# A change to a kernel

A Trainium2 kernel in raw Bass. Each change is traced through the code before it is run; then its result is given, and at the end why.

## The inputs

From the reference program:

~~~python
kernel_name = 'mk_xattn_ffn_d1_seqx_r8_e0f634'
~~~

The reference program's inputs, by name, type and shape:

~~~text
x: float32 [128, 64, 128]
ctx_1024: float32 [128, 64, 128]
mask_BxS2_bf0: bool [128, 64]
L0_xattn_Wq: float32 [128, 1024]
L0_xattn_Wk: float32 [128, 1024]
L0_xattn_Wv: float32 [128, 1024]
L0_xattn_Wo: float32 [1024, 128]
L0_xattn_bo: float32 [128]
L0_ffn_w_gate: float32 [512, 128]
L0_ffn_w_up: float32 [512, 128]
L0_ffn_w_down: float32 [128, 512]
~~~

## The kernel

This version passes the check below. Parts that the changes do not touch are left out, as marked.

~~~python
import math
from contextlib import ExitStack
import numpy as np
import concourse.bass as bass
from concourse import mybir
F32 = mybir.dt.float32
F32R = mybir.dt.float32r
BF16 = mybir.dt.bfloat16
U8 = mybir.dt.uint8
# ... lines 10 to 15 stand in the diff
EPS_LN = 1e-5
EPS_Q = 1e-5
QMAX = 127.0
def build(nc, x, ctx, mask, wq, wk, wv, wo, bo, w_gate, w_up, w_down, ident, causal, chooser, out):
    B, S, D = x.shape
    INNER = wq.shape[1]
    DH = 64
    H = INNER // DH
    HP = H // 2
    F = w_gate.shape[0]
    FB = F // P
    PAIRS = B * S // P
    TILES = PAIRS
    QB = 4
    R = P // QB
    QUADS = B // QB
    GP = 4
    GROUPS = PAIRS // GP
    BANK = 512
# ... lines 35 to 40 left out
    with ExitStack() as es:
        sb = lambda name, shape, dt=F32: es.enter_context(nc.sbuf_tensor(name, shape, dt))
        sem = lambda name: es.enter_context(nc.semaphore(name))
        ps = lambda name, n: es.enter_context(nc.psum_tensor(name, [P, n * BANK], F32))
        ps_up = ps("ps_up", 2)
        ps_low = ps("ps_low", 1)
        ps_kv = ps("ps_kv", 1)
        ps_a = ps("ps_a", 1)
        ps_b = ps("ps_b", 1)
        ps_g = ps("ps_g", 1)
        ps_u = ps("ps_u", 1)
        banks = [ps_up[:, 0:BANK], ps_up[:, BANK:], ps_low[:, :], ps_kv[:, :],
                 ps_a[:, :], ps_b[:, :], ps_g[:, :], ps_u[:, :]]
        id_sb = sb("id_sb", [P, P])
        causal_sb = sb("causal_sb", [P, S + R])
# ... lines 56 to 63 stand in the diff
        wd_t = sb("wd_t", [P, FB, D], BF16)
        ws = sb("ws", [P, 3])
        ws_rec = sb("ws_rec", [P, 3])
# ... lines 67 to 69 left out
        bias_up = sb("bias_up", [P, QUADS, S])
# ... lines 71 to 73 left out
        ctx_in = [sb(f"ctx_in{i}", [P, GP, D]) for i in range(2)]
        x_in = [sb(f"x_in{i}", [P, GP, D]) for i in range(2)]
        x_res = [sb(f"x_res{i}", [P, GP, D]) for i in range(2)]
        xn = [sb(f"xn{i}", [P, GP, D]) for i in range(2)]
# ... lines 78 to 91 stand in the diff
        row_sum = sb("row_sum", [P, 2, H])
        row_rec = sb("row_rec", [P, 2, H])
        st1, mv1, ve1, rs1 = sb("st1", [P, 2, 6]), sb("mv1", [P, 2, 2]), sb("ve1", [P, 2]), sb("rs1", [P, 2])
        st2, mv2, ve2, rs2 = sb("st2", [P, 2, 6]), sb("mv2", [P, 2, 2]), sb("ve2", [P, 2]), sb("rs2", [P, 2])
        xn2 = sb("xn2", [P, 2, D])
        xq = sb("xq", [P, 2, D])
# ... lines 98 to 101 left out
        hid = sb("hid", [P, 2, F])
        hid_b = sb("hid_b", [P, 2, F], BF16)
        hid_t = sb("hid_t", [P, 2, FB, P], BF16)
        amax3, clip3, rec3, qs3 = (sb(n, [P, 2]) for n in ("amax3", "clip3", "rec3", "qs3"))
        scratch = kp[1][:, :, :].rearrange("p a b -> p (a b)")
        cut = lambda i, n=1024: scratch[:, i * 1024:i * 1024 + n]
# ... lines 108 to 114 stand in the diff
        spare = kp[0][0:QB, :, :].rearrange("p a b -> p (a b)")
        mask_bf = spare[:, 2048:3072].bitcast(BF16)
        mask_u8 = spare[:, 4096:4608].bitcast(U8)
        choose_f = sb("choose_f", [QB, P])
        choose = sb("choose", [QB, P], BF16)
        wqkv_in = [sem(f"w{n}_in") for n in "kqv"]
        wo_in, ffn_in, id_in, mask_in, small_in, bo_in = (sem(n) for n in (
            "wo_in", "ffn_in", "id_in", "mask_in", "small_in", "bo_in"))
        ctx_loaded = [sem(f"ctx_loaded{i}") for i in range(2)]
# ... lines 124 to 137 stand in the diff
        ctxt_ready, xnt_ready, k_ready, v_ready, scores_ready = (sem(n) for n in (
            "ctxt_ready", "xnt_ready", "k_ready", "v_ready", "scores_ready"))
        pt_ready, attn_ready, xqt_ready, gate_ready, up_ready, ht_moved, down_ready = (sem(n) for n in (
            "pt_ready", "attn_ready", "xqt_ready", "gate_ready", "up_ready", "ht_moved", "down_ready"))
# ... lines 142 to 148 stand in the diff
            "x1_done", "ln2_step", "xq_ready", "h_step", "x2_done"))
        latesum_done, late_added = sem("latesum_done"), sem("late_added")
        shifted, normed, rstd1_done, rstd2_done, xres_ready, hb_ready, laterep_done = (sem(n) for n in (
            "shifted", "normed", "rstd1_done", "rstd2_done", "xres_ready", "hb_ready", "laterep_done"))
        HEADS_BY_PARITY = [*range(0, H, 2), *range(1, H, 2)]
        SUM_STEPS, LN1_STEPS, LN2_STEPS, H_STEPS = 4, 5, 12, 10
        V_UNITS = K_UNITS = 8
        N_BANK = (6, 7, 5, 3)
        live = lambda n, back=0: 0 <= n - back < QUADS
        makes_k = lambda n: live(n) and n // 2 + 1 < GROUPS
# ... lines 159 to 164 left out
        def _(sp):
            sp.dma_start(mask_u8.rearrange("b (n j) -> b n j", j=S),
                         mask.rearrange("(n b) j -> b n j", b=QB)).then_inc(mask_in, 16)
            sp.dma_start(causal_sb[:], causal).then_inc(small_in, 16)
            sp.dma_start(choose_f[:], chooser).then_inc(small_in, 16)
            sp.dma_start(id_sb[:], ident).then_inc(id_in, 16)
            for w, src in enumerate((wk, wq, wv)):
                sp.dma_start(w_raw[w], src).then_inc(wqkv_in[w], 16)
            def load_x(dst, g, done):
                for q in range(GP):
                    sp.dma_start(dst[:, q, :], tile_rows(x, GP * g + q)).then_inc(done, 16)
            load_x(x_in[0], 0, x_loaded[0])
            sp.dma_start(ctx_in[0][:], ctx_g[0]).then_inc(ctx_loaded[0], 16)
# ... lines 178 to 180 left out
            sp.dma_start(f_raw[:, 2, :], w_down).then_inc(ffn_in, 16)
            sp.dma_start(wo_sb, wo.rearrange("(a p) e -> p a e", p=P)).then_inc(wo_in, 16)
            sp.dma_start(bo_sb[:], bo.rearrange("(o d) -> o d", o=1).broadcast_to([P, D])).then_inc(bo_in, 16)
            load_x(x_res[0], 0, xres_loaded[0])
            load_x(x_in[1], 1, x_loaded[1])
            sp.dma_start(ctx_in[1][:], ctx_g[1]).then_inc(ctx_loaded[1], 16)
            def load_inputs(g):
                sp.wait_ge(xn_ready, GP * (g - 2) + GP)
# ... lines 189 to 205 stand in the diff
                sp.dma_start(tile_rows(out, k), x1[g % 2][:, k % GP, :]).then_inc(stored[g % 2], 16)
            load_inputs(2)
            for n in PERIODS:
                g, r = n // 2, n % 2
                if live(n, 2):
                    for c in range(2):
                        sp.wait_ge(hb_ready, 2 * (n - 2) + c + 1)
                        if live(n, 3):
                            sp.wait_ge(down_ready, n - 2)
                        sp.dma_start_transpose(hid_t[:, c, :, :], hid_b[:, c, :]).then_inc(ht_moved, 16)
# ... lines 216 to 226 stand in the diff
                    for c in range(2):
                        store(2 * (n - 2) + c)
            for i in range(2):
                sp.wait_ge(stored[i], 16 * GP * (GROUPS // 2))
        @block.tensor
        def _(pe):
            mm = nc.tensor.matmul
# ... lines 234 to 237 left out
            def transpose_ctx(par, dst):
                for k in range(GP):
                    t = nc.tensor.transpose(dst[:, k * P:(k + 1) * P], ctx_in[par][:, k, :], id_sb[:])
                t.then_inc(ctxt_ready, 1)
# ... lines 242 to 258 left out
            pe.wait_ge(ctx_loaded[0], 16)
# ... lines 260 to 262 left out
            for par in range(2):
                r = slice(DH * par, DH * par + DH)
                for half in range(2):
                    for k in range(4):
                        a = 4 * half + k
                        t = mm(banks[2 * par + half][:, k * P:(k + 1) * P], w_t[0][r, a, :], w_t[1][r, a, :],
                               start=True, stop=True)
                    t.then_inc(m_ready, 1)
            def k_unit(h, par, dst):
                hi, lo = m_hi[:, h % 2, h // 2, :], m_lo[:, h % 2, h // 2, :]
# ... lines 273 to 286 stand in the diff
                elif n == 3:
                    pe.wait_ge(m_lo_done, 2)
                if n == 4:
                    pe.wait_ge(wt_evac, 6)
                    pe.wait_ge(xn_ready, GP)
                    transpose_x(0, ps_a)
                if n == 8:
                    pe.wait_ge(absum_done, 3)
                    pe.wait_ge(const_set, 3)
                    mm(ps_low[:, 0:3], ones_sb, f_sum, start=True, stop=True).then_inc(mean_ready, 1)
                if n >= 4:
                    pe.wait_ge(k_evac, n - 3)
                k_unit(h, 0, banks[(6, 7, 0, 1)[n % 4]])
            def rest_of_setup():
                def transpose_ternary(w, dst):
                    pe.wait_ge(tern_step, 3 * w + 3)
                    for k in range(4):
                        t = nc.tensor.transpose(dst[:, k * P:(k + 1) * P], tern[w][:, k * P:(k + 1) * P], id_sb[:])
                    t.then_inc(tern_t, 1)
                pe.wait_ge(wo_in, 16)
                pe.wait_ge(k_evac, H)
                pe.wait_ge(m_lo_done, 4)
                for par in range(2):
                    r = slice(DH * par, DH * par + DH)
                    for half in range(2):
                        for k in range(4):
                            a = 2 * k + half
                            t = mm(banks[N_BANK[2 * par + half]][:, k * P:(k + 1) * P], w_t[2][r, a, :], wo_sb[r, a, :],
                                   start=True, stop=True)
                        t.then_inc(n_ready, 1)
                pe.wait_ge(xnt_evac, 1)
# ... lines 318 to 326 stand in the diff
            def fill(n, i):
                if i >= fills(n):
                    return
                if i == 0:
                    pe.wait_ge(biased, 2 * n + 1)
                elif i == 2:
                    pe.wait_ge(biased, 2 * n + 2)
                elif i >= 4:
# ... lines 335 to 344 stand in the diff
                    k_unit(8 * (n % 2) + i - V_UNITS, (n // 2 + 1) % 2, banks[i % 4])
            def wait_copied(n, i):
                if i < V_UNITS:
                    pe.wait_ge(v_evac, V_UNITS * n + i + 1)
                else:
                    pe.wait_ge(k_evac, H + K_UNITS * n + i - V_UNITS + 1)
# ... lines 351 to 370 stand in the diff
                for r in range(QB):
                    rows = slice((2 * r0 + 1) * P + r * R, (2 * r0 + 1) * P + r * R + R)
                    key = (r0 * QB + r) * S
                    t = mm(ps_low[r * R:(r + 1) * R, :], xn_t[par][:, rows],
                           kp[par][:, :, key:key + R], start=True, stop=True)
# ... lines 376 to 395 stand in the diff
                if not makes_k(n):
                    return
                if n >= 2:
                    pe.wait_ge(h_step, H_STEPS * (n - 2) + 4)
                if n == 0:
# ... lines 401 to 406 stand in the diff
                else:
                    pe.wait_ge(xn_ready, GP * (g + 2))
                    transpose_x((g + 1) % 2, ps_u)
            def down(n):
                pe.wait_ge(ht_moved, 32 * n + 32)
                for c in range(2):
                    for k in range(FB):
                        t = mm(ps_b[:, c * D:(c + 1) * D], hid_t[:, c, k, :], wd_t[:, k, :], start=(k == 0), stop=(k == FB - 1))
# ... lines 415 to 421 stand in the diff
                   start=True, stop=True).then_inc(late_ready, 1)
            def transpose_xq(n):
                for c in range(2):
                    pe.wait_ge(xq_ready, 2 * n + c + 1)
                    t = nc.tensor.transpose(ps_a[:, (2 + c) * D:(3 + c) * D], xq[:, c, :], id_sb[:])
                t.then_inc(xqt_ready, 1)
            def gate_up(n, c):
                if c == 0:
                    pe.wait_ge(xqt_evac, n + 1)
                    if n == 0:
                        pe.wait_ge(tern_evac, 3)
                    if n:
                        pe.wait_ge(h_step, H_STEPS * (n - 1) + 4)
                else:
                    pe.wait_ge(h_step, H_STEPS * n + 1)
                mm(ps_g[:, :], xq_t[:, c, :], wg_t[:], start=True, stop=True).then_inc(gate_ready, 1)
                if c == 0:
# ... lines 439 to 451 stand in the diff
                    if live(n, 2):
                        pe.wait_ge(x2_done, 2 * (n - 2) + 2)
# ... lines 454 to 461 stand in the diff
                    scores(n)
                if n == 0:
                    rest_of_setup()
                if live(n, 1):
# ... lines 466 to 500 stand in the diff
        def _(act):
            copy = lambda dst, src, **kw: nc.scalar.activation(dst, src, ACT.Copy, **kw)
            flat = lambda t: t.rearrange("p a d -> p (a d)")
# ... lines 504 to 509 stand in the diff
                    copy(flat(w_t[w][:, 4 * half:4 * half + 4, :]), banks[2 * w + half]).then_inc(wt_evac, 1)
            take_weights(0)
            take_weights(1)
            take_ctx(0, ps_g)
            take_weights(2)
            for k in range(4):
                act.wait_ge(m_ready, k + 1)
                copy(flat(m_hi[:, k // 2, 4 * (k % 2):4 * (k % 2) + 4, :]), banks[k], scale=SCALE).then_inc(m_hi_done, 1)
            def take_x(g, src):
                act.wait_ge(xnt_ready, g + 1)
                copy(xn_t[g % 2][:], src[:, :]).then_inc(xnt_evac, 1)
            def take_k(par, h, n, bank):
                act.wait_ge(k_ready, n)
                copy(kp[par][:, h, :], banks[bank]).then_inc(k_evac, 1)
# ... lines 524 to 527 left out
            def exponential(n, c):
                act.wait_ge(shifted, 2 * n + c + 1)
                t = (prob_up, prob_low)[c]
                nc.scalar.activation(t[:], t[:], ACT.Exp).then_inc(exp_done, 1)
            def rest_of_setup():
                def take_ternary(w, dst, src):
                    act.wait_ge(tern_t, w + 1)
# ... lines 535 to 541 stand in the diff
                take_ternary(1, wu_t[:, :], ps_u[:, :])
                take_ternary(2, flat(wd_t[:, :, :]), ps_a[:, :])
            def take(n, i):
                if i >= fills(n):
# ... lines 546 to 556 stand in the diff
            def take_turn(n):
                if makes_k(n):
                    if n % 2 == 0:
                        take_ctx(n // 2 + 1, ps_u)
                    else:
                        take_x(n // 2 + 1, ps_u)
            def round_hid(n, c):
                act.wait_ge(h_step, H_STEPS * n + 9)
                copy(hid[:, c, :], hid[:, c, :], scale=qs3[:, c:c + 1], bias=ROUND).then_inc(hq_ready, 1)
            def take_xq(n):
                act.wait_ge(xqt_ready, n + 1)
                copy(xq_t[:, :, :].rearrange("p c i -> p (c i)"), ps_a[:, 2 * D:4 * D], bias=-ROUND).then_inc(xqt_evac, 1)
            def tanh(n, c):
                act.wait_ge(gate_ready, 2 * n + c + 1)
                act.wait_ge(ln2_step, LN2_STEPS * n + 11)
                nc.scalar.activation(gated[:, c, :], ps_g[:, :], ACT.Tanh, scale=g_half[:, c:c + 1]).then_inc(tanh_done, 1)
            def take_probs(n, part):
                act.wait_ge(pt_ready, 3 * n + part + 1)
                copy(flat(prob_t[:, 4 * part:4 * part + 4, :]), ps_b[:, :]).then_inc(pt_evac, 1)
            for n in PERIODS:
                if n == 0:
                    rest_of_setup()
                if live(n, 2):
                    round_hid(n - 2, 0)
                    round_hid(n - 2, 1)
                take(n, 0)
# ... lines 583 to 615 stand in the diff
        def _(dve):
            v = nc.vector
            v.memset(ones_sb, 1.0).then_inc(const_set, 1)
            v.memset(neg_half[:], -0.5).then_inc(const_set, 1)
            v.memset(neg_round[:], -ROUND).then_inc(const_set, 1)
            flat = lambda t: t.rearrange("p a d -> p (a d)")
# ... lines 622 to 626 left out
            for k in range(4):
# ... lines 628 to 630 left out
                v.scalar_tensor_tensor(bias_up[:, quads, :], masked, -FLT_MAX,
                                       causal_sb[:, 0:S].rearrange("p (o j) -> p o j", o=1).broadcast_to([P, n_bank, S]),
                                       ALU.mult, ALU.min).then_inc(bias_done, 1)
                v.scalar_tensor_tensor(bias_low[:, quads, :], masked[:, :, 0:R], -FLT_MAX,
                                       causal_sb[:, S:].rearrange("p (o j) -> p o j", o=1).broadcast_to([P, n_bank, R]),
                                       ALU.mult, ALU.min).then_inc(bias_done, 1)
            def ln1_stats(m):
                g = m // 2
                if m % 2 == 0:
                    dve.wait_ge(x_loaded[g % 2], 16 * GP * (g // 2 + 1))
# ... lines 641 to 646 left out
                v.tensor_scalar(ve1[:], mv1[:, :, 1], EPS_LN, None, ALU.add).then_inc(ln1_step, 1)
            def ln1_apply(m):
                g = m // 2
                dve.wait_ge(rstd1_done, m + 1)
                for c in range(2):
                    q = 2 * (m % 2) + c
                    v.tensor_scalar(xn[g % 2][:, q, :], x_in[g % 2][:, q, :], mv1[:, c, 0:1], rs1[:, c:c + 1],
                                    ALU.subtract, ALU.mult).then_inc(xn_ready, 1)
            def split_ctx(g, src):
                dve.wait_ge(ctxt_evac, g + 1)
                v.tensor_tensor(ct_lo[g % 2][:], src[:, :], ct_hi[g % 2][:].bitcast(F32), ALU.subtract).then_inc(ctlo_ready, 1)
                v.tensor_reduce(late_sum[g % 2][:], src.rearrange("p (b j) -> p b j", j=S)[:, :, R:], AX,
                                ALU.add).then_inc(latesum_done, 1)
            def low_part(dst, src, hi, factor, done):
                v.scalar_tensor_tensor(flat(dst), src, factor, flat(hi).bitcast(F32),
                                       ALU.mult, ALU.subtract).then_inc(done, 1)
            def m_low(k):
                dve.wait_ge(m_hi_done, k + 1)
                half = slice(4 * (k % 2), 4 * (k % 2) + 4)
                low_part(m_lo[:, k // 2, half, :], banks[k], m_hi[:, k // 2, half, :], SCALE, m_lo_done)
            ln1_stats(0)
            ln1_apply(0)
            split_ctx(0, ps_g)
            ln1_stats(1)
            m_low(0)
            ln1_apply(1)
            for k in range(1, 4):
                m_low(k)
            dve.wait_ge(ffn_in, 48)
            for w in range(3):
                v.tensor_reduce(f_sum[:, w:w + 1], f_raw[:, w, :], AX, ALU.add,
                                apply_absolute_value=True).then_inc(absum_done, 1)
            dve.wait_ge(mean_ready, 1)
            v.tensor_scalar(ws[:], ps_low[:, 0:3], 1.0 / (F * D), EPS_Q, ALU.mult, ALU.max).then_inc(mean_done, 1)
            dve.wait_ge(mean_done, 1)
            v.reciprocal(ws_rec[:], ws[:]).then_inc(mean_done, 1)
            v.tensor_scalar(ws_half[:], ws[:, 0:1], 0.5, None, ALU.mult).then_inc(mean_done, 1)
            dve.wait_ge(mean_done, 3)
            for w in range(3):
                v.tensor_scalar(tern[w], f_raw[:, w, :], ws_rec[:, w:w + 1], ROUND,
                                ALU.mult, ALU.add).then_inc(tern_step, 1)
                dve.wait_ge(tern_step, 3 * w + 1)
                v.tensor_scalar(tern[w], tern[w], ROUND, 1.0, ALU.subtract, ALU.min).then_inc(tern_step, 1)
                dve.wait_ge(tern_step, 3 * w + 2)
                v.tensor_scalar(tern[w], tern[w], -1.0, None, ALU.max).then_inc(tern_step, 1)
            dve.wait_ge(bias_done, 8)
            v.tensor_reduce(bias_top[:], bias_low[:], AX, ALU.max).then_inc(unseen_step, 1)
# ... lines 694 to 717 stand in the diff
                dve.wait_ge(sum_step, SUM_STEPS * n + 3)
                v.reciprocal(row_rec[:, :, :], row_sum[:, :, :]).then_inc(sum_step, 1)
            def first_residual(n):
                g, cols = n // 2, slice(2 * (n % 2), 2 * (n % 2) + 2)
                x1_n = x1[g % 2][:, cols, :]
                if g >= 2:
                    dve.wait_ge(stored[g % 2], 16 * GP * (g // 2))
                dve.wait_ge(attn_ready, n + 1)
                dve.wait_ge(late_added, n + 1)
                v.tensor_tensor(x1_n, ps_a[:, 0:2 * D].rearrange("p (c d) -> p c d", d=D), x_res[g % 2][:, cols, :],
                                ALU.add).then_inc(x1_done, 1)
# ... lines 729 to 735 left out
                v.tensor_scalar(ve2[:], mv2[:, :, 1], EPS_LN, None, ALU.add).then_inc(ln2_step, 1)
# ... lines 737 to 767 left out
            def scale_hid(n):
# ... lines 769 to 774 left out
                dve.wait_ge(h_step, f + 6)
                v.tensor_scalar(clip3[:], clip3[:], EPS_Q, None, ALU.max).then_inc(h_step, 1)
                dve.wait_ge(h_step, f + 7)
                v.reciprocal(rec3[:], clip3[:]).then_inc(h_step, 1)
                dve.wait_ge(h_step, f + 8)
                v.scalar_tensor_tensor(qs3[:], rec3[:], QMAX, h_scale[:], ALU.mult, ALU.mult).then_inc(h_step, 1)
                v.tensor_scalar(o_scale[:], clip3[:], ws[:, 2:3], 1.0 / QMAX, ALU.mult, ALU.mult).then_inc(h_step, 1)
            def second_residual(n):
                dve.wait_ge(down_ready, n + 1)
                dve.wait_ge(h_step, H_STEPS * n + 10)
                for c in range(2):
                    o = x1[n // 2 % 2][:, 2 * (n % 2) + c, :]
                    v.scalar_tensor_tensor(o, ps_b[:, c * D:(c + 1) * D], o_scale[:, c:c + 1], o,
                                           ALU.mult, ALU.add).then_inc(x2_done, 1)
            def add_late(n):
# ... lines 790 to 792 left out
                dve.wait_ge(xres_ready, g + 1)
                v.scalar_tensor_tensor(o, ps_b[:, 2 * D:3 * D], unseen[:, n:n + 1], o, ALU.mult, ALU.add).then_inc(late_added, 1)
# ... lines 795 to 802 stand in the diff
                if pairs:
                    ln1_stats(pairs[0])
                if live(n, 1):
                    quantise_x(n - 1)
                if makes_k(n) and n % 2 == 0:
                    split_ctx(n // 2 + 1, ps_u)
                if live(n):
                    sum_rows(n, 0)
                    sum_rows(n, 1)
                    invert_sums(n)
                if live(n, 2):
# ... lines 814 to 827 left out
        def _(pool):
            p = nc.gpsimd
            def rstd(dst, src, done):
                p.tensor_tensor(dst[:], src[:], neg_half[:], ALU.pow).then_inc(done, 1)
# ... lines 832 to 836 left out
            def spread_late(g):
# ... lines 838 to 840 left out
                p.tensor_copy(late_rep[:], late_sum[g % 2][:].rearrange("p (b o) -> p b o", o=1)
                              .broadcast_to([P, 2 * QB, R])).then_inc(laterep_done, 1)
# ... lines 843 to 845 left out
            def rows(t, heads, keys):
                return t.rearrange("p (h o) -> p h o", o=1).broadcast_to([P, heads, keys])
# ... lines 848 to 853 left out
            for n in PERIODS:
                g = n // 2
                if live(n, 2):
                    for c in range(2):
                        pool.wait_ge(hq_ready, 2 * (n - 2) + c + 1)
                        if n > 2:
# ... lines 860 to 869 stand in the diff
                for m in ln1_pairs(n)[0:1]:
                    rstd1(m)
# ... lines 872 to 880 stand in the diff
                if n % 2 == 1 and makes_k(n):
                    residual(g + 1)
                    spread_late(g + 1)
_INS = ["x", "ctx_1024", "mask_BxS2_bf0", "L0_xattn_Wq", "L0_xattn_Wk", "L0_xattn_Wv", "L0_xattn_Wo",
        "L0_xattn_bo", "L0_ffn_w_gate", "L0_ffn_w_up", "L0_ffn_w_down"]
# ... lines 886 to 892 stand in the diff
        arrays[f"in_{name}"] = a
    S = inputs["x"].shape[1]
    R = S // 2
    i, j = np.arange(P)[:, None] % R, np.arange(S)[None, :]
# ... lines 897 to 905 left out
~~~

## The check

Each version is built for the chip and then run in the instruction-level simulator with its race detector on. The run must end, and the outputs must be finite and agree with the reference within bounds. A version can fail by a data race, a semaphore race, a deadlock, NaN or inf, wrong values, a read of memory that it has not written, or a refusal by the build. The simulator fills memory that was never written with NaN and refuses most reads of bytes that still belong to an earlier tile. The race detector takes semaphore waits and drains, with what follows from them, as order. Queue order serves between TensorE's matmuls and transposes, except in the row-tile case below; on another engine it does not order a compute instruction's write after an earlier compute instruction's read, whatever the distance. It also counts as data races, when nothing orders them, two engines on one PSUM bank and 32-partition quadrant, reads included; two matmuls from different row tiles of one tiling mode into one bank and quadrant; and two Pool instructions in which different Q7 cores both read or both write the same 16 partitions, the cores being counted from each operand's start partition. A wait on an engine's compute instruction covers its earlier compute instructions. Most reads of SBUF or PSUM bytes last written under another tensor's name are refused, padding included.

## Change 1, to the kernel above

~~~diff
--- before.py
+++ after.py
@@ -10,6 +10,7 @@
 ALU = mybir.AluOpType
 ACT = mybir.ActivationFunctionType
 AX = mybir.AxisListType.X
+AXY = mybir.AxisListType.XY
 P = 128
 FLT_MAX = float(np.finfo(np.float32).max)
 ROUND = 1.5 * 2.0**23
@@ -56,8 +57,7 @@
         bo_sb = sb("bo_sb", [P, D])
         m_hi = sb("m_hi", [P, 2, HP, D], F32R)
         m_lo = sb("m_lo", [P, 2, HP, D], F32R)
-        n_hi = sb("n_hi", [P, 2, HP, D], F32R)
-        n_lo = sb("n_lo", [P, 2, HP, D], F32R)
+        n_w = sb("n_w", [P, 2, HP, D])
         n_sum = sb("n_sum", [P, D])
         wg_t = sb("wg_t", [P, F], BF16)
         wu_t = sb("wu_t", [P, F], BF16)
@@ -78,14 +78,13 @@
         xn_t = [sb(f"xn_t{i}", [P, GP * P]) for i in range(2)]
         ct_hi = [sb(f"ct_hi{i}", [P, GP * P], F32R) for i in range(2)]
         ct_lo = [sb(f"ct_lo{i}", [P, GP * P], F32R) for i in range(2)]
+        ct = [sb(f"ct{i}", [P, GP * P]) for i in range(2)]
         late_sum = [sb(f"late_sum{i}", [P, 2 * GP]) for i in range(2)]
         late_rep = sb("late_rep", [P, 2 * QB, R])
         kp = [sb(f"kp{i}", [P, H, GP * P]) for i in range(2)]
         x1 = [sb(f"x1_{i}", [P, GP, D]) for i in range(2)]
-        v_rows = [sb(f"v_rows{i}", [P, HP, D]) for i in range(4)]
-        vp = [sb(f"vp{i}", [P, 2, HP, D]) for i in range(2)]
-        vq = [sb(f"vq{i}", [P, 2, QB, D]) for i in range(2)]
-        prob_up = sb("prob_up", [P, H, S])
+        vp = sb("vp", [P, QB, 2, QB, D])
+        prob_up = sb("prob_up", [P, 2, H, R])
         prob_low = sb("prob_low", [P, H, R])
         prob_t = sb("prob_t", [P, HP + QB, P])
         row_max = [sb(f"row_max{i}", [P, H]) for i in range(2)]
@@ -108,7 +107,7 @@
         w_raw = [cut(0), cut(1), cut(2)]
         w_t = [cut(3 + i).rearrange("p (a d) -> p a d", d=D) for i in range(3)]
         wo_sb = cut(6).rearrange("p (a d) -> p a d", d=D)
-        f_raw = vp[1][:, :, :, :].rearrange("p b a e -> p (b a e)")[:, 0:3 * F].rearrange("p (w f) -> p w f", w=3)
+        f_raw = vp[:, :, :, :, :].rearrange("p b c a e -> p (b c a e)")[:, 0:3 * F].rearrange("p (w f) -> p w f", w=3)
         tern = [hid[:, 0, :], hid[:, 1, :], gated[:, 1, :]]
         ones_sb = xn2[:, 0, :]
         f_sum = row_sum[:, 0, 0:3]
@@ -124,14 +123,12 @@
         x_loaded = [sem(f"x_loaded{i}") for i in range(2)]
         xres_loaded = [sem(f"xres_loaded{i}") for i in range(2)]
         stored = [sem(f"stored{i}") for i in range(2)]
-        vp_moved = [sem(f"vp_moved{i}") for i in range(4)]
-        vq_moved = [sem(f"vq_moved{i}") for i in range(4)]
         const_set, absum_done, mean_ready, mean_done, tern_step = (sem(n) for n in (
             "const_set", "absum_done", "mean_ready", "mean_done", "tern_step"))
         wt_ready, wt_evac, tern_t, tern_evac = (sem(n) for n in (
             "wt_ready", "wt_evac", "tern_t", "tern_evac"))
-        m_ready, m_hi_done, m_lo_done, n_ready, n_hi_done, n_lo_done = (sem(n) for n in (
-            "m_ready", "m_hi_done", "m_lo_done", "n_ready", "n_hi_done", "n_lo_done"))
+        m_ready, m_hi_done, m_lo_done, n_ready, n_done = (sem(n) for n in (
+            "m_ready", "m_hi_done", "m_lo_done", "n_ready", "n_done"))
         nsum_ready, nsum_done = sem("nsum_ready"), sem("nsum_done")
         mask_step, maskrow_ready, bias_done, unseen_step = (sem(n) for n in (
             "mask_step", "maskrow_ready", "bias_done", "unseen_step"))
@@ -142,7 +139,7 @@
         late_ready = sem("late_ready")
         ctxt_evac, xnt_evac, k_evac, v_evac, pt_evac, xqt_evac, exp_done, tanh_done = (sem(n) for n in (
             "ctxt_evac", "xnt_evac", "k_evac", "v_evac", "pt_evac", "xqt_evac", "exp_done", "tanh_done"))
-        hq_ready = sem("hq_ready")
+        hq_ready, ct_evac = sem("hq_ready"), sem("ct_evac")
         ctlo_ready, biased, max_done, sum_step, ln1_step, xn_ready = (sem(n) for n in (
             "ctlo_ready", "biased", "max_done", "sum_step", "ln1_step", "xn_ready"))
         x1_done, ln2_step, xq_ready, h_step, x2_done = (sem(n) for n in (
@@ -189,17 +186,6 @@
                 load_x(x_in[g % 2], g, x_loaded[g % 2])
                 sp.wait_ge(ctxt_ready, g - 1)
                 sp.dma_start(ctx_in[g % 2][:], ctx_g[g]).then_inc(ctx_loaded[g % 2], 16)
-            def move_v(n, i):
-                c, h2 = i // 2, i % 2
-                sp.wait_ge(v_evac, V_UNITS * n + 2 * i + 2)
-                for b in range(2):
-                    sp.dma_start(vp[c][h2 * S:(h2 + 1) * S, b, :, :],
-                                 v_rows[i][b * S:(b + 1) * S, :, :]).then_inc(vp_moved[i], 16)
-                for a2 in range(2):
-                    h4 = 2 * a2 + h2
-                    for b in range(2):
-                        sp.dma_start(vq[c][h4 * R:(h4 + 1) * R, b, :, :],
-                                     v_rows[i][b * S:b * S + R, QB * a2:QB * a2 + QB, :]).then_inc(vq_moved[i], 16)
             def store(k):
                 sp.wait_ge(x2_done, k + 1)
                 g = k // GP
@@ -216,11 +202,6 @@
                 if makes_k(n) and r == 1:
                     sp.wait_ge(x1_done, 2 * g)
                     load_x(x_res[(g + 1) % 2], g + 1, xres_loaded[(g + 1) % 2])
-                if live(n):
-                    if n:
-                        sp.wait_ge(attn_ready, n)
-                    for i in range(4):
-                        move_v(n, i)
                 if live(n) and r == 1 and g + 3 < GROUPS:
                     load_inputs(g + 3)
                 if live(n, 2):
@@ -273,14 +254,16 @@
                 mm(dst, hi, ct_hi[par][:], start=True, stop=False)
                 mm(dst, hi, ct_lo[par][:], start=False, stop=False)
                 mm(dst, lo, ct_hi[par][:], start=False, stop=True).then_inc(k_ready, 1)
-            def v_unit(p, u, dst):
-                h2, half = u // 2, u % 2
-                hi, lo = (w[:, h2, 4 * half:4 * half + 4, :].rearrange("p a e -> p (a e)") for w in (n_hi, n_lo))
-                par, cols = p // GP % 2, slice(p % GP * P, p % GP * P + P)
-                mm(dst, ct_hi[par][:, cols], hi, start=True, stop=False)
-                mm(dst, ct_hi[par][:, cols], lo, start=False, stop=False)
-                mm(dst, ct_lo[par][:, cols], hi, start=False, stop=True).then_inc(v_ready, 1)
+            def v_unit(n, u, dst):
+                par, col = n // 2 % 2, (n % 2 * 2 * QB + u) * R
+                for h4 in range(QB):
+                    t = mm(dst[h4 * R:(h4 + 1) * R, :], ct[par][:, col:col + R],
+                           n_w[:, h4 % 2, QB * (h4 // 2):QB * (h4 // 2) + QB, :].rearrange("p a e -> p (a e)"),
+                           start=True, stop=True)
+                t.then_inc(v_ready, 1)
             pe.wait_ge(ctlo_ready, 1)
+            pe.wait_ge(latesum_done, 1)
+            pe.wait_ge(ct_evac, 1)
             for n, h in enumerate(HEADS_BY_PARITY):
                 if n % 4 == 0:
                     pe.wait_ge(m_lo_done, n // 4 + 1)
@@ -318,9 +301,9 @@
                 for a in range(HP):
                     t = mm(ps_a[:, 0:D], w_t[2][:, a, :], wo_sb[:, a, :], start=(a == 0), stop=(a == HP - 1))
                 t.then_inc(nsum_ready, 1)
-                pe.wait_ge(n_lo_done, 1)
+                pe.wait_ge(n_done, 1)
                 transpose_ternary(0, ps_g)
-                pe.wait_ge(n_lo_done, 2)
+                pe.wait_ge(n_done, 2)
                 transpose_ternary(1, ps_u)
                 pe.wait_ge(nsum_done, 1)
                 transpose_ternary(2, ps_a)
@@ -335,10 +318,12 @@
                     wait_copied(n, i - 4)
                 elif i == 3 and n:
                     wait_copied(n - 1, fills(n - 1) - 1)
-                if n == 0 and i < 4:
-                    pe.wait_ge(n_lo_done, 4 if i == 3 else i + 1)
+                if i == 0:
+                    pe.wait_ge(ct_evac, n // 2 + 1)
+                if n == 0 and i == 0:
+                    pe.wait_ge(n_done, 4)
                 if i < V_UNITS:
-                    v_unit(2 * n + i // 4, i % 4, banks[i % 4])
+                    v_unit(n, i, banks[i % 4])
                 else:
                     if i == V_UNITS and n % 2 == 0:
                         pe.wait_ge(ctlo_ready, n // 2 + 2)
@@ -351,20 +336,18 @@
             def scores(n):
                 g, r0, par = n // 2, n % 2, n // 2 % 2
                 if r0 == 0:
-                    pe.wait_ge(k_evac, H * g + (H // 2 if g else H))
+                    pe.wait_ge(k_evac, H * g + H)
                     pe.wait_ge(xnt_evac, g + 1)
                 if n == 0:
                     pe.wait_ge(mean_done, 1)
                 else:
                     wait_copied(n - 1, fills(n - 1) - 3)
                 for half in range(2):
-                    if g and r0 == 0 and half == 1:
-                        pe.wait_ge(k_evac, H * g + H)
                     for r in range(QB):
                         rows = slice(2 * r0 * P + r * R, 2 * r0 * P + r * R + R)
                         key = (r0 * QB + r) * S
                         t = mm(ps_up[r * R:(r + 1) * R, half * BANK:(half + 1) * BANK], xn_t[par][:, rows],
-                               kp[par][:, half * 8:half * 8 + 8, key:key + S], start=True, stop=True)
+                               kp[par][:, :, key + half * R:key + half * R + R], start=True, stop=True)
                 t.then_inc(scores_ready, 1)
                 if n:
                     wait_copied(n - 1, fills(n - 1) - 2)
@@ -376,20 +359,18 @@
                 t.then_inc(scores_ready, 1)
             def attend(n):
                 pe.wait_ge(pt_evac, 3 * n + 3)
-                for i in range(4):
-                    pe.wait_ge(vp_moved[i], 32 * n + 32)
-                    pe.wait_ge(vq_moved[i], 64 * n + 64)
+                pe.wait_ge(v_evac, V_UNITS * n + V_UNITS)
                 if n:
                     pe.wait_ge(x1_done, n)
                     pe.wait_ge(xqt_evac, n)
                 for a in range(HP):
                     for r in range(QB):
-                        t = mm(ps_a[r * R:(r + 1) * R, 0:D], prob_t[:, a, r * R:(r + 1) * R], vp[r // 2][:, r % 2, 4 * (a % 2) + a // 2, :],
+                        t = mm(ps_a[r * R:(r + 1) * R, 0:D], prob_t[:, a, r * R:(r + 1) * R], vp[:, r, a // QB, a % QB, :],
                                start=(a == 0), stop=(a == HP - 1))
                 for a in range(QB):
                     for r in range(QB):
-                        t = mm(ps_a[r * R:(r + 1) * R, D:2 * D], prob_t[:, HP + a, r * R:(r + 1) * R],
-                               vq[r // 2][:, r % 2, a, :], start=(a == 0), stop=(a == QB - 1))
+                        t = mm(ps_a[r * R:(r + 1) * R, D:2 * D], prob_t[:, HP + a, r * R:(r + 1) * R], vp[:, r, 0, a, :],
+                               start=(a == 0), stop=(a == QB - 1))
                 t.then_inc(attn_ready, 1)
             def turn(n):
                 g = n // 2
@@ -401,6 +382,7 @@
                     pe.wait_ge(tern_evac, 2)
                 if n == 1:
                     pe.wait_ge(latesum_done, 2)
+                    pe.wait_ge(ct_evac, 2)
                 if n % 2 == 0:
                     pe.wait_ge(ctx_loaded[(g + 1) % 2], 16 * ((g + 1) // 2 + 1))
                     transpose_ctx((g + 1) % 2, ps_u)
@@ -415,7 +397,7 @@
                 t.then_inc(down_ready, 1)
             def late(n):
                 if n == 0:
-                    pe.wait_ge(n_lo_done, 3)
+                    pe.wait_ge(n_done, 3)
                     pe.wait_ge(nsum_done, 1)
                 pe.wait_ge(laterep_done, n // 2 + 1)
                 mm(ps_b[:, 2 * D:3 * D], late_rep[:, n % 2 * QB:n % 2 * QB + QB, :].rearrange("p b i -> p (b i)"), n_sum[:],
@@ -439,13 +421,14 @@
                     if makes_k(n + 1):
                         if (n + 1) % 2 == 0:
                             pe.wait_ge(latesum_done, (n + 1) // 2 + 2)
+                            pe.wait_ge(ct_evac, (n + 1) // 2 + 2)
                         else:
                             pe.wait_ge(xnt_evac, (n + 1) // 2 + 2)
                 else:
                     pe.wait_ge(h_step, H_STEPS * n + 2)
                 mm(ps_u[:, :], xq_t[:, c, :], wu_t[:], start=True, stop=True).then_inc(up_ready, 1)
             def prob_transposes(n, part):
-                flat = (prob_low if part == 2 else prob_up)[:, :, :].rearrange("p h j -> p (h j)")
+                flat = (prob_low[:, :, :] if part == 2 else prob_up[:, part, :, :]).rearrange("p h j -> p (h j)")
                 pe.wait_ge(normed, 3 * n + part + 1)
                 if part == 0:
                     pe.wait_ge(late_added, n + 1)
@@ -454,8 +437,7 @@
                 else:
                     pe.wait_ge(pt_evac, 3 * n + part)
                 for k in range(4):
-                    a = 4 * (part % 2) + k
-                    t = nc.tensor.transpose(ps_b[:, k * P:(k + 1) * P], flat[:, a * P:(a + 1) * P], id_sb[:])
+                    t = nc.tensor.transpose(ps_b[:, k * P:(k + 1) * P], flat[:, k * P:(k + 1) * P], id_sb[:])
                 t.then_inc(pt_ready, 1)
             for n in PERIODS:
                 if live(n):
@@ -466,35 +448,35 @@
                     attend(n - 1)
                 fill(n, 0)
                 fill(n, 1)
-                turn(n)
                 fill(n, 2)
                 fill(n, 3)
+                fill(n, 4)
+                fill(n, 5)
+                fill(n, 6)
+                fill(n, 7)
+                turn(n)
+                if live(n, 1):
+                    transpose_xq(n - 1)
+                fill(n, 8)
                 if live(n):
                     late(n)
                 if live(n, 2):
                     down(n - 2)
-                fill(n, 4)
-                if live(n, 1):
-                    transpose_xq(n - 1)
-                fill(n, 5)
-                fill(n, 6)
                 if live(n, 1):
                     gate_up(n - 1, 0)
-                fill(n, 7)
-                fill(n, 8)
                 fill(n, 9)
+                fill(n, 10)
                 if live(n):
                     prob_transposes(n, 0)
-                fill(n, 10)
+                fill(n, 11)
                 if live(n, 1):
                     gate_up(n - 1, 1)
                 if live(n):
                     prob_transposes(n, 1)
-                fill(n, 11)
                 fill(n, 12)
+                fill(n, 13)
                 if live(n):
                     prob_transposes(n, 2)
-                fill(n, 13)
                 fill(n, 14)
                 fill(n, 15)
         @block.scalar
@@ -504,6 +486,7 @@
             def take_ctx(g, src):
                 act.wait_ge(ctxt_ready, g + 1)
                 copy(ct_hi[g % 2][:], src[:, :]).then_inc(ctxt_evac, 1)
+                copy(ct[g % 2][:], src[:, :]).then_inc(ct_evac, 1)
             def take_weights(w):
                 for half in range(2):
                     act.wait_ge(wt_ready, 2 * w + half + 1)
@@ -535,7 +518,7 @@
                     copy(dst, src).then_inc(tern_evac, 1)
                 for k in range(4):
                     act.wait_ge(n_ready, k + 1)
-                    copy(flat(n_hi[:, k // 2, 4 * (k % 2):4 * (k % 2) + 4, :]), banks[N_BANK[k]]).then_inc(n_hi_done, 1)
+                    copy(flat(n_w[:, k // 2, 4 * (k % 2):4 * (k % 2) + 4, :]), banks[N_BANK[k]]).then_inc(n_done, 1)
                 act.wait_ge(nsum_ready, 1)
                 copy(n_sum[:], ps_a[:, 0:D], scale=1.0 / (S * R)).then_inc(nsum_done, 1)
                 take_ternary(0, wg_t[:, :], ps_g[:, :])
@@ -546,11 +529,9 @@
                     return
                 if i < V_UNITS:
                     act.wait_ge(v_ready, V_UNITS * n + i + 1)
-                    j = i // 2
                     if n:
-                        act.wait_ge(vp_moved[j], 32 * n)
-                        act.wait_ge(vq_moved[j], 64 * n)
-                    copy(flat(v_rows[j][:, 4 * (i % 2):4 * (i % 2) + 4, :]), banks[i % 4]).then_inc(v_evac, 1)
+                        act.wait_ge(attn_ready, n)
+                    copy(flat(vp[:, i // 2, i % 2, :, :]), banks[i % 4]).then_inc(v_evac, 1)
                 else:
                     u = i - V_UNITS
                     take_k((n // 2 + 1) % 2, 8 * (n % 2) + u, H + K_UNITS * n + u + 1, i % 4)
@@ -583,33 +564,33 @@
                 take(n, 1)
                 if live(n):
                     exponential(n, 0)
-                take_turn(n)
                 take(n, 2)
                 if live(n):
                     exponential(n, 1)
                 take(n, 3)
                 take(n, 4)
-                if live(n, 1):
-                    take_xq(n - 1)
                 take(n, 5)
                 take(n, 6)
+                take(n, 7)
+                take_turn(n)
+                if live(n, 1):
+                    take_xq(n - 1)
+                take(n, 8)
                 if live(n, 1):
                     tanh(n - 1, 0)
-                take(n, 7)
-                take(n, 8)
                 take(n, 9)
+                take(n, 10)
                 if live(n):
                     take_probs(n, 0)
-                take(n, 10)
+                take(n, 11)
                 if live(n, 1):
                     tanh(n - 1, 1)
                 if live(n):
                     take_probs(n, 1)
-                take(n, 11)
                 take(n, 12)
+                take(n, 13)
                 if live(n):
                     take_probs(n, 2)
-                take(n, 13)
                 take(n, 14)
                 take(n, 15)
         @block.vector
@@ -694,24 +675,25 @@
             dve.wait_ge(unseen_step, 1)
             v.tensor_scalar(unseen[:], bias_top[:], -FLT_MAX, float(R), ALU.is_le, ALU.mult).then_inc(unseen_step, 1)
             dve.wait_ge(unseen_step, 2)
-            def rest_of_setup():
-                for k in range(4):
-                    dve.wait_ge(n_hi_done, k + 1)
-                    half = slice(4 * (k % 2), 4 * (k % 2) + 4)
-                    low_part(n_lo[:, k // 2, half, :], banks[N_BANK[k]], n_hi[:, k // 2, half, :], 1.0, n_lo_done)
+            by_head = prob_up[:, :, :, :].rearrange("p c h j -> p h c j")
             def shift_scores(n):
                 dve.wait_ge(scores_ready, 2 * n + 1)
-                v.tensor_tensor(prob_up[:], ps_up[:, :].rearrange("p (h j) -> p h j", j=S),
-                                bias_up[:, n:n + 1, :].broadcast_to([P, H, S]), ALU.add).then_inc(biased, 1)
+                v.tensor_tensor(prob_up[:], ps_up[:, :].rearrange("p (c h j) -> p c h j", c=2, j=R),
+                                bias_up[:, n, :].rearrange("p (c o j) -> p c o j", c=2, o=1).broadcast_to([P, 2, H, R]),
+                                ALU.add).then_inc(biased, 1)
                 dve.wait_ge(scores_ready, 2 * n + 2)
                 v.tensor_tensor(prob_low[:], ps_low[:, :].rearrange("p (h j) -> p h j", j=R),
                                 bias_low[:, n:n + 1, :].broadcast_to([P, H, R]), ALU.add).then_inc(biased, 1)
-                for c in range(2):
-                    dve.wait_ge(biased, 2 * n + c + 1)
-                    v.tensor_reduce(row_max[c][:], (prob_up, prob_low)[c][:], AX, ALU.max).then_inc(max_done, 1)
+                dve.wait_ge(biased, 2 * n + 1)
+                v.tensor_reduce(row_max[0][:], by_head, AXY, ALU.max).then_inc(max_done, 1)
+                dve.wait_ge(biased, 2 * n + 2)
+                v.tensor_reduce(row_max[1][:], prob_low[:], AX, ALU.max).then_inc(max_done, 1)
             def sum_rows(n, c):
                 dve.wait_ge(exp_done, 2 * n + c + 1)
-                v.tensor_reduce(row_sum[:, c, :], (prob_up, prob_low)[c][:], AX, ALU.add).then_inc(sum_step, 1)
+                if c == 0:
+                    v.tensor_reduce(row_sum[:, 0, :], by_head, AXY, ALU.add).then_inc(sum_step, 1)
+                else:
+                    v.tensor_reduce(row_sum[:, 1, :], prob_low[:], AX, ALU.add).then_inc(sum_step, 1)
             def invert_sums(n):
                 dve.wait_ge(sum_step, SUM_STEPS * n + 2)
                 v.tensor_scalar(row_sum[:, 1, :], row_sum[:, 1, :], unseen[:, n:n + 1], None, ALU.add).then_inc(sum_step, 1)
@@ -795,8 +777,6 @@
             for n in PERIODS:
                 if live(n):
                     shift_scores(n)
-                if n == 0:
-                    rest_of_setup()
                 if live(n, 1):
                     first_residual(n - 1)
                 pairs = ln1_pairs(n)
@@ -860,10 +840,11 @@
                             pool.wait_ge(ht_moved, 32 * (n - 2))
                         p.tensor_tensor(hid_b[:, c, :], hid[:, c, :], neg_round[:].broadcast_to([P, F]), ALU.add).then_inc(hb_ready, 1)
                 if live(n):
-                    for c in range(2):
-                        pool.wait_ge(max_done, 2 * n + c + 1)
-                        t = (prob_up, prob_low)[c]
-                        p.tensor_tensor(t[:], t[:], rows(row_max[c][:], H, (S, R)[c]), ALU.subtract).then_inc(shifted, 1)
+                    pool.wait_ge(max_done, 2 * n + 1)
+                    p.tensor_tensor(prob_up[:], prob_up[:], row_max[0][:].rearrange("p (c h o) -> p c h o", c=1, o=1)
+                                    .broadcast_to([P, 2, H, R]), ALU.subtract).then_inc(shifted, 1)
+                    pool.wait_ge(max_done, 2 * n + 2)
+                    p.tensor_tensor(prob_low[:], prob_low[:], rows(row_max[1][:], H, R), ALU.subtract).then_inc(shifted, 1)
                 if live(n, 1):
                     pool.wait_ge(ln2_step, LN2_STEPS * (n - 1) + 5)
                     rstd(rs2, ve2, rstd2_done)
@@ -872,9 +853,8 @@
                 if live(n):
                     pool.wait_ge(sum_step, SUM_STEPS * n + 4)
                     for half in range(2):
-                        heads = slice(8 * half, 8 * half + 8)
-                        p.tensor_tensor(prob_up[:, heads, :], prob_up[:, heads, :],
-                                        rows(row_rec[:, 0, heads], 8, S), ALU.mult).then_inc(normed, 1)
+                        p.tensor_tensor(prob_up[:, half, :, :], prob_up[:, half, :, :],
+                                        rows(row_rec[:, 0, :], H, R), ALU.mult).then_inc(normed, 1)
                     p.tensor_tensor(prob_low[:], prob_low[:], rows(row_rec[:, 1, :], H, R), ALU.mult).then_inc(normed, 1)
                 for m in ln1_pairs(n)[1:]:
                     rstd1(m)
@@ -886,7 +866,7 @@
 def kernel(**inputs):
     import concourse.bacc as bacc
     from concourse.bass_utils import run_bass_kernel_spmd
-    nc = bacc.Bacc("TRN2", target_bir_lowering=False, num_devices=1, dynamic_dma_scratch_size=4096)
+    nc = bacc.Bacc("TRN2", target_bir_lowering=False, num_devices=1)
     arrays, args = {}, []
     for name in _INS:
         a = np.ascontiguousarray(inputs[name])
~~~

### Trace

1. Hunks in diff order.
 - `AXY` added; `n_hi`/`n_lo` become one F32 `n_w`.
 - `ct[2]` added; `v_rows` and `vq` removed; `vp` becomes `[P, QB, 2, QB, D]`; `prob_up` becomes `[P, 2, H, R]`.
 - `f_raw` is aliased into the new `vp`.
 - Semaphores `vp_moved`, `vq_moved`, `n_hi_done`, `n_lo_done` removed; `n_done`, `ct_evac` added. `move_v` and its calls removed from SP.
 - `v_unit` becomes four column-tiled matmuls from `ct` and `n_w`; setup waits on `latesum_done` and `ct_evac`.
 - `fill`, `scores`, `attend`, `turn`, `late`, `gate_up`, `prob_transposes` reindexed; the period orders of PE and ACT change.
 - ACT `take_ctx` gains a second copy; `take` writes `vp`.
 - DVE `rest_of_setup` removed; shift, max and sum reindexed; Pool subtract and multiply reindexed.
 - `dynamic_dma_scratch_size=4096` removed.

2. Shapes. `ps_up` holds H·S in two 512-word banks and `ps_g[:, :]` holds F, so H = 16, S = 64, F = 512, D = 128, R = 32, HP = 8. Space per partition: `n_hi`/`n_lo` to `n_w` frees 8192; `ct` takes 4096; `v_rows` frees 16384; `vq` frees 8192; old and new `vp` are both 16384. That frees 28672 bytes. The Trainium skill gives a 16 KiB scratch carveout, so the scratch would grow by about 12288. The sum shrinks. `f_raw` needs 1536 words of 4096.

3. Does the V layout match the probabilities? `n_ready` entry k, kk holds `a = 2*kk + half`, so `n_w[:, par, 4*half+kk]` is head 4kk + 2·half + par. `v_unit` uses `h4 % 2` and `QB*(h4//2)`, which gives head 4kk + h4 on rows 32·h4. For n = 1, u = 7, col = (8+7)·32 = 480, ending at 512, the last column. `take` puts unit i into `vp[:, i//2, i%2]`: batch i//2, key half i%2. `prob_up[:, part]` flattened in 128-column pieces gives partition 32·h4 + j and head 4k + h4. `attend` pairs `prob_t[:, a]` with `vp[:, r, a//QB, a%QB]`: for a = 5, key half 1, k = 1. They agree, and the low part uses key half 0. Closed.

4. Are the scores and bias consistent? `kp[par][:, :, key+half*R : ...+R]` streams 16×32 = 512 columns, so `ps_up` is ordered (c, h, j), as the rearrange in `shift_scores` states. Bias c, j is broadcast over h. `by_head` is [P, 16, 2, 32] and an XY reduce leaves [P, 16]. Pool touches only SBUF, with all operands starting at partition 0. No value fault.

5. Are `vp` overwrites ordered? `take(n, i)` for n > 0 waits `attn_ready >= n`, after `attend(n-1)` has read `vp`. `attend` waits `v_evac >= 8n + 8`, the last V copy of that quad. For the first writes, `f_raw` was read by DVE for `tern`. `fill(0, 0)` waits `biased >= 1`, which DVE issues after those reads, and a wait on a compute instruction covers earlier compute instructions of that engine. ACT's first `take` waits `v_ready`, which follows. Closed.

6. Can the new order deadlock? Period 0: PE runs `scores(0)`, setup, then fills 0 to 7, with `fill(0, 4)` waiting `v_evac >= 1`. ACT runs setup, take 0, take 1, exponential 0, and so on; exponential waits on Pool, which waits on DVE `max_done`, which needs only the scores. `turn` follows fill 7 and `take_turn` follows take 7, the same relative order. In period 1, `take(1, 0)` wants `attn_ready >= 1`, and `attend(0)` precedes `fill(1, 0)`. In a middle period, fill 8 wants `ctlo_ready` from a `split_ctx` whose input `turn` has already issued. No cycle appears in the printed lines.

7. Bank reuse by PE after the context copy: setup waits `ctlo_ready`, `latesum_done` and `ct_evac` before bank 6 is rewritten; `turn(1)` waits `latesum_done >= 2` and `ct_evac >= 2`; `gate_up` waits `ct_evac` for later even periods. PE against both readers is covered.

8. Are the two readers of that bank ordered against each other? ACT now issues
 `copy(ct_hi[g % 2][:], src[:, :]).then_inc(ctxt_evac, 1)`
 `copy(ct[g % 2][:], src[:, :]).then_inc(ct_evac, 1)`
 For g = 0, src is `ps_g`, all 128 partitions of one bank. DVE's `split_ctx` is unchanged: `dve.wait_ge(ctxt_evac, g + 1)`, then `v.tensor_tensor(ct_lo..., src[:, :], ...)`, then a `tensor_reduce` of src. At g = 0 the wait passes at `ctxt_evac = 1`, set when the first ACT copy ends. The second ACT copy reads `ps_g` from then on, and DVE reads `ps_g` from then on too.

9. Does another wait put DVE after `ct_evac`? The waits on `ct_evac` in the diff are all on PE. Before `split_ctx(0, ps_g)`, DVE's waits concern `x_loaded`, `ln1_step`, `rstd1_done` and the mask and bias steps; none follows the second copy. In the other direction ACT has no wait between the two copies. Its next wait on `wt_ready` comes later. The pair is unordered in both directions.

10. Do two reads count? The Trainium skill's PSUM page says ScalarE read against VectorE read on one bank and quadrant raises `PSUM_COLLISION`, and the check counts reads too. The same pair recurs on `ps_u` for every later group, in `take_ctx(n // 2 + 1, ps_u)` against `split_ctx(n // 2 + 1, ps_u)`.

11. Weighing: layout, space, `vp` reuse and queue order hold on the printed lines. The fault is the ACT copy into `ct` beside DVE's reads of the same bank, present from setup on every schedule, since the wait that releases DVE is raised one instruction too early. A report of a PSUM bank conflict between the scalar and vector engines is the forecast.

Verdict before the run: it fails with a data race (chance of passing: 4 in 100).

### Result

The version failed with a data race.

~~~text
PsumBankConflict: PSUM bank conflict (core 0): DVE READ(ps_g) and the earlier Activation READ(ps_g) both use PSUM bank 6, partitions 0-31, and nothing orders them: the earlier instruction is Activation instruction #6 and engine DVE is only synchronized with Activation instructions through #5.
Prior Instruction I-6731 : ACT Activation out=[dt.float32@ct0_set:[[512, 128], [1, 512]]] in=[dt.float32@ps_g_set:[[512, 128], [1, 512]], 0, 1, 0] func=ActivationFunctionType.Copy  update:S[ct_evac]++1
Current Instruction I-8847 : DVE TensorTensor wait:S[ctxt_evac]>=1 out=[dt.float32r@ct_lo0_set:[[512, 128], [1, 512]]] in=[dt.float32@ps_g_set:[[512, 128], [1, 512]], dt.float32@ct_hi0_set:[[512, 128], [1, 512]]] op=AluOpType.subtract  update:S[ctlo_ready]++1
~~~

## Trying a fix

Steps 8 and 9 found it: I-8847, released by `ctxt_evac` >= 1, reads `ps_g` while I-6731, which raises `ct_evac`, still may. `split_ctx` must wait for the second copy; this one wait also cures the later `ps_u` groups and covers the first copy.

~~~diff
--- before.py
+++ after.py
@@ -635,5 +635,5 @@
                                     ALU.subtract, ALU.mult).then_inc(xn_ready, 1)
             def split_ctx(g, src):
-                dve.wait_ge(ctxt_evac, g + 1)
+                dve.wait_ge(ct_evac, g + 1)
                 v.tensor_tensor(ct_lo[g % 2][:], src[:, :], ct_hi[g % 2][:].bitcast(F32), ALU.subtract).then_inc(ctlo_ready, 1)
                 v.tensor_reduce(late_sum[g % 2][:], src.rearrange("p (b j) -> p b j", j=S)[:, :, R:], AX,
~~~

Each `take_ctx` raises `ct_evac` once, so the count `g + 1` is right, and both DVE reads then follow both ACT reads. ACT issues the second copy directly after the first and waits for nothing of DVE between them, so no cycle arises. Space and values stay as they were. The remaining risk is a second fault hidden behind this early stop, in the new period order or in left-out lines; the printed waits give no sign of one. Chance of passing: 85 in 100.

The patched version passed the check.

The run confirms that with DVE waiting for `ct_evac` the version ends with right values and no race reported, though it was not run on a chip. The patch cures the fault for `ps_g` and for `ps_u`, since both go through `split_ctx`. It gives up only the overlap of DVE's reads with the second copy, which was the fault itself. No printed wait now uses `ctxt_evac`; its increment stays. The printed lines show no other place to mend.

## Why change 1 failed

The deciding rule stands in the check and in the PSUM page of the Trainium skill: accesses by two engines to one bank and quadrant conflict when nothing orders them, read against read included. Before the change ACT made one copy of the context out of that bank, so `ctxt_evac` covered every ACT read of that context.

On a chip the results can be wrong too: the Trainium skill measured ScalarE and VectorE reads of one bank and quadrant raising `PSUM_COLLISION`, mostly with wrong data. This kernel was not run on one.

The trace in hindsight. Steps 8 to 10 decided it, and they hold. The recounts hold too: 8192 + 16384 + 8192 - 4096 = 28672 bytes freed, and `col` of 480. Step 9's claim that no earlier DVE wait follows the second copy passes over left-out lines in the mask setup and in `ln1_stats`; the message's "through #5" settles it. Step 6's freedom from deadlock also leans on unprinted lines. The first run stopped too early to test it, but the patched version, which keeps the new period order, ran to the end. The recurrence on `ps_u` in step 10 follows from the code but no run showed it on its own; the patched version orders that pair by the same wait.

To carry over. When an engine gains a second read of a PSUM bank after the instruction whose semaphore releases another engine to that bank, check that the second read and the other engine's accesses to the same bank and quadrant are still ordered, even if both engines only read. Here the other engine's wait has to cover the last read; a wait that holds the second read back until the other engine is done would order them too.
